# A change to a kernel

A Trainium2 kernel in raw Bass. Each change is traced through the code before it is run; then its result is given, and at the end why.

## The inputs

From the reference program:

~~~python
kernel_name = 'mk_gnn_preln_d4_gnn_r8_c6f7a5'
~~~

The reference program's inputs, by name, type and shape:

~~~text
x: float32 [6250, 96]
src: int32 [200000]
dst: int32 [200000]
edge_attr_32: float32 [200000, 32]
L0_gnn_W_in: float32 [96, 96]
L0_gnn_b_in: float32 [96]
L0_gnn_gcn_W: float32 [3, 96, 96]
L0_gnn_gcn_b: float32 [3, 96]
L0_gnn_W_out: float32 [96, 96]
L0_gnn_b_out: float32 [96]
L1_gnn_W1: float32 [96, 96]
L1_gnn_b1: float32 [96]
L1_gnn_a1: float32 [1]
L1_gnn_W2: float32 [96, 96]
L1_gnn_b2: float32 [96]
L2_gnn_mW1: float32 [128, 96]
L2_gnn_mb1: float32 [96]
L2_gnn_mW2: float32 [96, 96]
L2_gnn_mb2: float32 [96]
L2_gnn_gW1: float32 [128, 96]
L2_gnn_gb1: float32 [96]
L2_gnn_gW2: float32 [96, 1]
L2_gnn_gb2: float32 [1]
L2_gnn_uW1: float32 [192, 96]
L2_gnn_ub1: float32 [96]
L2_gnn_uW2: float32 [96, 96]
L2_gnn_ub2: float32 [96]
L2_gnn_ln_g: float32 [96]
L2_gnn_ln_b: float32 [96]
L3_gnn_qW: float32 [96, 96]
L3_gnn_kW: float32 [96, 96]
L3_gnn_vW: float32 [96, 96]
~~~

## The kernel

This version passes the check below. Parts that the changes do not touch are left out, as marked.

~~~python
from contextlib import ExitStack
import numpy as np
import concourse.bass as bass
from concourse import mybir
F32 = mybir.dt.float32
BF16 = mybir.dt.bfloat16
I32 = mybir.dt.int32
ALU = mybir.AluOpType
ACT = mybir.ActivationFunctionType
AX_X = mybir.AxisListType.X
N = 6250
E = 200000
D = 96
# ... lines 14 to 16 left out
P = 128
TILES = -(-N // P)
# ... lines 19 to 23 left out
CH = 125
STEPS = E // CH
U = 16
# ... lines 27 to 32 stand in the diff
TRASH = P
AROWS = 50 * P
assert AROWS >= N + TRASH
# ... lines 36 to 39 left out
PARTS = 3
HALF = (TILES + 1) // 2
GW = 3 * D
# ... lines 43 to 46 left out
C_ID, C_TRI, C_IOTA = 0, P, 2 * P
C_BEFORE = C_IOTA + GRP * P
C_TRASH = C_BEFORE + P
C_GRP = C_TRASH + 1
# ... lines 51 to 58 stand in the diff
    c[:, C_TRI:C_TRI + P] = np.triu(np.ones((P, P)))
    c[:, C_IOTA:C_IOTA + GRP * P] = np.arange(GRP * P)
    c[:, C_BEFORE:C_BEFORE + P] = np.tril(np.ones((P, P)), -1)
# ... lines 62 to 64 left out
def build(nc, x, src, dst, src_rows, dst_rows, edge_t, consts, weights, bias, gcn_b, scalars, gate_w, mg_edge, out):
    def dram(name, shape, dt=F32):
        return nc.dram_tensor(name, shape, dt, kind="Internal").ap()
    table = dram("table", (NPAD, D))
    table_mg = dram("table_mg", (NPAD, 2 * D))
# ... lines 70 to 77 stand in the diff
    def by_chunk(ap):
        return ap.rearrange("(p s) f -> p s f", p=CH)
    def by_tile(ap):
        return ap.rearrange("(t p) f -> p t f", p=P)
    with ExitStack() as ctx:
        def sb(name, shape, dt=F32):
            return ctx.enter_context(nc.sbuf_tensor(name, shape, dt))
        def ps(name, shape, dt=F32):
            return ctx.enter_context(nc.psum_tensor(name, shape, dt))
        def sem(name):
            return ctx.enter_context(nc.semaphore(name))
# ... lines 89 to 91 left out
        V = sb("V", [P, TILES, D])
        AGG = sb("AGG", [P, TILES, AW])
        G = sb("G", [P, 2, U, GW])
        A = sb("A", [P, 2, U, 2 * D])
        R = sb("R", [CH, 2, U, AW])
        M = sb("M", [CH, U, AW])
        EA = sb("EA", [P, 2, EG, CH])
        keep = sb("keep", [CH, STEPS])
        kp = sb("kp", [CH, 2, U])
        si = [sb(f"si{h}", [CH, U], I32) for h in (0, 1)]
        di = [sb(f"di{h}", [CH, U], I32) for h in (0, 1)]
        ai = [sb(f"ai{h}", [CH, U], I32) for h in (0, 1)]
        vi = [sb(f"vi{h}", [CH, U], BF16) for h in (0, 1)]
        cont = sb("cont", [CH, 1])
# ... lines 106 to 112 stand in the diff
        B = sb("B", [P, len(BIASES) + 3, D])
        gw2 = sb("gw2", [P, D])
        sc = sb("sc", [P, 2])
        BD = sb("BD", [P, EG, 2, D])
        hT = sb("hT", [D, 2, GRP * P])
        deg = sb("deg", [P, TILES])
# ... lines 119 to 125 stand in the diff
        scratch = AGG[:, :, :].rearrange("p t f -> p (t f)")
        dst_i = scratch[0:CH, 0:STEPS].bitcast(I32)
        dst_hi = scratch[0:CH, STEPS:2 * STEPS]
        dst_lo = scratch[0:CH, 2 * STEPS:3 * STEPS]
        OH = M[:, :, :].rearrange("p u f -> p (u f)")[:, 0:2 * GRP * P].rearrange("p (k n) -> p k n", k=2)
        g_flat = G[:, :, :, :].rearrange("p h u f -> p (h u f)")
        a_flat = A[:, :, :, :].rearrange("p h u f -> p (h u f)")
# ... lines 133 to 148 left out
        zeros_bf = a_flat[:, 0:TILES * P // 2].bitcast(BF16)
# ... lines 150 to 152 left out
        krow = V[:, :, :].rearrange("p t f -> p (t f)")[0:CH, 0:2 * U * CH].bitcast(I32).rearrange(
# ... lines 154 to 156 left out
        fill_zeros = g_flat[0:CH, 2304:2304 + FILL_W]
        gmg = [G[0:CH, h, :, 0:2 * D] for h in (0, 1)]
        p_tr = [ps(f"p_tr{k}", [P, 512]) for k in (0, 1)]
# ... lines 160 to 165 stand in the diff
        flags_ready = sem("flags_ready")
        flags_summed = sem("flags_summed")
        flag_ready = sem("flag_ready")
        cleared = sem("cleared")
        adj_cleared = sem("adj_cleared")
        fill_cleared = sem("fill_cleared")
# ... lines 172 to 189 left out
        hT_ready = sem("hT_ready")
        product = sem("product")
        product_used = sem("product_used")
        table_ready = sem("table_ready")
# ... lines 194 to 200 stand in the diff
        open_ready = sem("open_ready")
        edge_landed = [sem(f"edge_landed{h}") for h in (0, 1)]
        edge_product = sem("edge_product")
        edge_added = sem("edge_added")
        gelu_done = sem("gelu_done")
# ... lines 206 to 213 left out
        fill_landed = [sem(f"fill_landed{h}") for h in (0, 1)]
        heads_landed = sem("heads_landed")
        nodes_spread = sem("nodes_spread")
# ... lines 217 to 222 left out
        scattered = [[sem(f"scattered{n}_{a}") for a in range(ACCS)] for n in range(ATTEND + 1)]
# ... lines 224 to 227 left out
        sp_passed = sem("sp_passed")
        block = ctx.enter_context(nc.Block())
        def wait(eng, s, v):
            if not isinstance(v, int) or v > 0:
                eng.wait_ge(s, v)
        def first(i):
            return isinstance(i, int) and i == 0
# ... lines 235 to 246 left out
        def passed(eng, s):
            eng.sem_inc(s, 1)
# ... lines 249 to 255 left out
        def acc_steps(a):
            return len(range(a, U, ACCS))
# ... lines 258 to 261 left out
        def wait_scattered(eng, n, i, h):
            if not first(i):
                for a in range(ACCS):
                    eng.wait_ge(scattered[n][a], i * (32 * acc_steps(a)) + 16 * acc_steps(a) * (h - 1))
        at_batch = lambda i, h: bass.ds(i * (2 * U) + U * h, U)
# ... lines 267 to 269 left out
        def _(sp):
            def load(to, of, slow=False):
                sp.dma_start(to, of, allow_slow_non_contiguous=slow).then_inc(inputs_landed, 16)
            sp.wait_ge(keys_cleared, 4)
            for rows, to in ((src_c, key_s), (dst_c, key_d)):
                sp.dma_start(to[:, LAGS:LAGS + STEPS], rows).then_inc(keys_landed, 16)
                sp.dma_start(to[1:CH, 0:LAGS], rows[0:CH - 1, STEPS - LAGS:STEPS]).then_inc(keys_landed, 16)
                sp.dma_start(to[0:CH - 1, LAGS + STEPS:wide], rows[1:CH, 0:LAGS]).then_inc(keys_landed, 16)
# ... lines 278 to 292 left out
            def clear_sums():
                for a in range(ACCS):
                    sp.dma_start(acc_d[a].rearrange("(p t) f -> p (t f)", p=P),
                                 g_flat[:, 0:AROWS // P * AW]).then_inc(zeros_landed, 16)
            sp.wait_ge(cleared, 2)
            clear_sums()
            def put_table(k, to, of):
                sp.wait_ge(table_ready, k)
# ... lines 301 to 309 stand in the diff
            def sum_pass():
                def body(i, last=False):
                    for h in (0, 1):
                        sp.wait_ge(rows_landed[h], (i + 1) * (16 * U))
# ... lines 314 to 339 stand in the diff
                    if b == 0:
                        put_entries(0)
                    with sp.Fori(max(b * per, 1), (b + 1) * per) as i:
                        put_entries(i)
                for h in (0, 1):
                    sp.wait_ge(entry_stored[h], 16 * U * ITER)
            def load_blocks(n):
                def block_of(d, b):
                    for c, (lo, hi) in enumerate(((0, HALF), (HALF, TILES))):
# ... lines 349 to 353 left out
                if n == 0:
                    sp.wait_ge(adj_cleared, 16 * TILES)
                    sp.wait_ge(parts_ready, 1)
                tiles(sp, block_of, n)
            def scatter_pass(n, fast, stored):
                q = place(n, fast)
                key_rows = src_rows if n == ATTEND else dst_rows
                def lists(h, i):
                    load_src(h, i, lists_landed)
                    if not fast:
                        sp.dma_start(di[h][:, :], dst_c[:, at_batch(i, h)]).then_inc(lists_landed[h], 16)
# ... lines 365 to 377 stand in the diff
                if q:
                    sp.wait_ge(zeros_wanted, q)
                    clear_sums()
                lists(0, 0)
                lists(1, 0)
# ... lines 383 to 399 stand in the diff
                for a, to in enumerate((scratch, g_flat, a_flat)):
                    sp.dma_start(to[:, 0:TILES * AW].rearrange("p (t f) -> p t f", t=TILES),
# ... lines 402 to 428 left out
        def _(pool):
            pool.memset(g_flat, 0.0).then_inc(cleared, 1)
            pool.memset(a_flat[:, 0:TILES * P // 2], 0.0).then_inc(cleared, 1)
            def gather(to, of, at, s):
                pool.indirect_dma_start(out=to, out_offset=None, in_=of,
                                        in_offset=bass.IndirectOffsetOnAxis(ap=at, axis=0)).then_inc(s, 16)
            def scatter_some(to, of, at, last, s):
                pool.indirect_dma_start(out=to, out_offset=bass.IndirectOffsetOnAxis(ap=at, axis=0), in_=of,
                                        in_offset=None, bounds_check=last, oob_is_err=False).then_inc(s, 16)
# ... lines 438 to 444 stand in the diff
                            gather(G[0:CH, h, j, 0:2 * D], table_mg, si[h][:, j:j + 1], rows_landed[h])
                pool.wait_ge(table_stored, 16 * 2)
                turns(pool, body)
                for h in (0, 1):
                    pool.wait_ge(sums_stored[h], 16 * ITER)
                for t in range(TILES):
                    gather(AGG[:, t, 0:MW], run_m, ends[:, t:t + 1], ends_landed)
            def store_adjacency():
                pool.wait_ge(adj_cleared, 16 * TILES)
                with pool.Fori(0, ITER) as i:
# ... lines 455 to 460 left out
            def scatter_pass(n, fast, stored):
                q = place(n, fast)
                def gathers(h, i):
                    if not first(i):
                        pool.wait_ge(gathered_used[h], i + q * ITER)
                    pool.wait_ge(lists_landed[h], (i + (q * ITER + 1)) * (16 if fast else 32))
                    passed(pool, pool_passed)
                    of = table if n < CONVS else table_mg if n == GATE else table_q
# ... lines 469 to 472 left out
                def scatters(h, i):
                    pool.wait_ge(comb_ready, i * 2 + (1 + h + q * 2 * ITER))
                    passed(pool, pool_passed)
                    for j in range(U):
                        a = j % ACCS
                        before = i * (32 * acc_steps(a)) + 16 * (h * acc_steps(a) + j // ACCS)
                        if not isinstance(before, int) or before > 0:
                            pool.wait_ge(scattered[n][a], before)
                            passed(pool, pool_passed)
                        pool.indirect_dma_start(out=acc_d[a],
                                                out_offset=bass.IndirectOffsetOnAxis(ap=ai[h][:, j:j + 1], axis=0),
                                                in_=R[:, h, j, :], in_offset=None,
                                                compute_op=ALU.add).then_inc(scattered[n][a], 16)
# ... lines 486 to 495 stand in the diff
                scatters(0, 0)
                with pool.Fori(1, ITER) as i:
# ... lines 498 to 501 left out
                scatters(1, ITER - 1)
# ... lines 503 to 514 left out
        def _(pe):
# ... lines 516 to 520 left out
            at = {}
            def degrees():
                counts = p_e[0][:, 0:TILES]
                def count(i, h, first=False, last=False):
                    pe.wait_ge(onehot_ready, i * 2 + (1 + h))
                    for j in range(U):
                        mm = pe.matmul(counts, lo_bits[h][:, j, :], hi_bits[h][:, j, 0:TILES],
                                       start=first and j == 0, stop=last and j == U - 1)
                    mm.then_inc(onehot_used, 1)
                count(0, 0, first=True)
                count(0, 1)
                with pe.Fori(1, ITER - 1) as i:
                    count(i, 0)
                    count(i, 1)
                count(ITER - 1, 0)
                count(ITER - 1, 1, last=True)
                pe.wait_ge(deg_ready, 1)
                pe.matmul(p_mm[0][:, 0:TILES], C[:, C_TRI:C_TRI + P], deg[:, :], start=True, stop=True)
                pe.matmul(p_mm[1][:, 0:TILES], C[:, C_TRI + P - 1:C_TRI + P].to_broadcast((P, P)), deg[:, :],
                          start=True, stop=True).then_inc(cum_ready, 1)
            def dense(h_in, ws):
                at["stage"] += 1
                pe.wait_ge(nodes_ready, at["stage"])
                def turn(g):
                    k = at["turn"] + g
                    wait(pe, hT_ready, k - 1)
                    for t in range(GRP * g, min(GRP * g + GRP, TILES)):
                        o = (t - GRP * g) * P
                        mm = pe.transpose(p_tr[k % 2][0:D, o:o + P], h_in[:, t, 0:D], ident)
                    mm.then_inc(turned, 1)
                turn(0)
                for g in range(GROUPS):
# ... lines 553 to 555 left out
                    pe.wait_ge(hT_ready, k + 1)
                    for w in ws:
                        wait(pe, product_used, at["mm"] - 1)
                        for t in range(GRP * g, min(GRP * g + GRP, TILES)):
                            o = t - GRP * g
                            mm = pe.matmul(p_mm[at["mm"] % 2][:, o * D:(o + 1) * D],
                                           hT[:, k % 2, o * P:(o + 1) * P], W[:, WEIGHTS.index(w), :],
                                           start=True, stop=True)
                        mm.then_inc(product, 1)
                        at["mm"] += 1
                at["turn"] += GROUPS
            def close():
                for g in range(GROUPS):
                    pe.wait_ge(open_ready, g + 1)
                    wait(pe, product_used, at["mm"] - 1)
                    for t in range(GRP * g, min(GRP * g + GRP, TILES)):
                        o = t - GRP * g
                        mm = pe.matmul(p_mm[at["mm"] % 2][:, o * MW:(o + 1) * MW], OH[:, g % 2, o * P:(o + 1) * P],
                                       R[:, 1, U - 1, 0:MW], start=True, stop=True)
                    mm.then_inc(product, 1)
                    at["mm"] += 1
            def adjacency(n):
                pe.wait_ge(parts_ready, n + 1)
                def tile(d, b):
# ... lines 580 to 585 left out
                    for c, (lo, hi) in enumerate(((0, HALF), (HALF, TILES))):
                        pe.wait_ge(block_landed[b][c], landed)
                        for s in range(lo, hi):
                            mm = pe.matmul(p_e[b][:, 0:PARTS * D], blk[b][:, s * P:(s + 1) * P],
                                           parts[:, s, :, :].rearrange("p k f -> p (k f)"),
                                           start=s == 0, stop=s == TILES - 1)
                        mm.then_inc(block_used, 1)
                tiles(pe, tile, n)
            def edge_products(i, h):
                pe.wait_ge(edge_landed[h], i * 16 + 16)
                for g in range(U // EG):
                    wait(pe, edge_added, i * (2 * U // EG) + (h * U // EG + g - 1))
                    for c in (0, 1):
                        mm = pe.matmul(p_e[2 * (g % 2) + c][0:CH, 0:4 * D], EA[:, h, g, :],
                                       BD[:, 2 * c:2 * c + 2, :, :].rearrange("p a b f -> p (a b f)"),
# ... lines 601 to 610 stand in the diff
                def body(i):
                    for h in (0, 1):
                        if n == GATE:
                            edge_products(i, h)
                        pe.wait_ge(msg_ready, i * 2 + (1 + h + base))
                        wait(pe, comb_ready, i * 2 + (h + base))
                        for j in range(U):
                            mm = pe.matmul(p_c[j // 4][0:CH, (j % 4) * P:(j % 4) * P + width(n)], same[h][:, j, :],
                                           M[:, j, 0:width(n)], start=True, stop=True)
                        mm.then_inc(combined, 1)
                turns(pe, body)
            def way(fast):
# ... lines 623 to 643 left out
                dense(AGG, ["L2_gnn_mW2"])
                dense(H, ["uW1_x"])
                dense(V, ["uW1_a"])
                dense(T, ["L2_gnn_uW2"])
                dense(H, ["L3_gnn_qW", "L3_gnn_kW", "L3_gnn_vW"])
                scatter_pass(ATTEND, fast)
# ... lines 650 to 655 stand in the diff
                at["root"] += 1
                act.wait_ge(root_wanted, at["root"])
                act.activation(st[:, 1, :], st[:, 0, :], ACT.Sqrt).then_inc(root_ready, 1)
            def dense(n_w=1):
                for g in range(GROUPS):
                    k = at["turn"]
                    act.wait_ge(turned, k + 1)
                    if g >= 2:
                        act.wait_ge(product, at["mm"] + (g - 1) * n_w)
                    cols = min(GRP, TILES - GRP * g) * P
                    act.activation(hT[:, k % 2, 0:cols], p_tr[k % 2][0:D, 0:cols], ACT.Copy).then_inc(hT_ready, 1)
                    at["turn"] += 1
                at["mm"] += n_w * GROUPS
            def gate(i, h):
                act.wait_ge(logit_ready, i * 2 + (1 + h))
                act.activation(small[:, 1, 0:U], small[:, 0, 0:U], ACT.Sigmoid, bias=sc[0:CH, 1:2]
                               ).then_inc(gate_ready, 1)
# ... lines 673 to 683 stand in the diff
                base = place(n, fast) * 2 * ITER
                def body(i):
                    for h in (0, 1):
                        if n == GATE:
                            act.wait_ge(edge_added, i * (2 * U // EG) + (h + 1) * (U // EG))
                            act.activation(gmg[h], gmg[h], ACT.Gelu).then_inc(gelu_done, 1)
                            gate(i, h)
                        if n == ATTEND:
                            act.wait_ge(score_ready, i * 2 + (1 + h))
                            act.activation(M[:, :, D:AW], small[:, 1, :].rearrange("p (u e) -> p u e", u=U),
                                           ACT.Exp).then_inc(exp_ready, 1)
                        act.wait_ge(combined, i * 2 + (1 + h + base))
                        wait_scattered(act, n, i, h)
                        for k in range(U // 4):
                            cp = act.activation(R[:, h, 4 * k:4 * k + 4, 0:width(n)],
                                                p_c[k][0:CH, :].rearrange("p (u f) -> p u f", u=4)[:, :, 0:width(n)],
                                                ACT.Copy)
                        cp.then_inc(comb_ready, 1)
# ... lines 702 to 713 stand in the diff
                root()
                root()
# ... lines 716 to 736 left out
                act.activation(T[:, :, :], T[:, :, :], ACT.Gelu).then_inc(gelu_nodes, 1)
# ... lines 738 to 744 left out
        def _(dve):
            at = {}
# ... lines 747 to 755 left out
            dve.memset(key_d[:, LAGS:LAGS + STEPS], 0).then_inc(keys_cleared, 1)
            dve.memset(key_d[:, LAGS + STEPS:wide], 1 << 30).then_inc(keys_cleared, 1)
            dve.memset(BD[:, :, :, :], 0.0).then_inc(bd_cleared, 1)
# ... lines 759 to 768 left out
            dve.tensor_tensor(flags[:, 2:3], flags[:, 0:1], flags[:, 1:2], ALU.add).then_inc(flags_ready, 1)
            dve.wait_ge(flags_summed, 1)
            dve.tensor_copy(flag[:, :], p_mm[0][:, 0:1]).then_inc(flag_ready, 1)
# ... lines 772 to 826 left out
            def rsqrt(plus):
                at["root"] += 1
                dve.tensor_scalar(st[:, 0, :], st[:, 0, :], plus, None, ALU.add).then_inc(root_wanted, 1)
                dve.wait_ge(root_ready, at["root"])
                dve.reciprocal(st[:, 2, :], st[:, 1, :])
                dve.drain()
                dve.tensor_tensor(st[:, 1, :], st[:, 2, :], st[:, 2, :], ALU.mult)
                dve.drain()
                dve.tensor_tensor(st[:, 1, :], st[:, 1, :], st[:, 0, :], ALU.mult)
                dve.drain()
                dve.tensor_scalar(st[:, 1, :], st[:, 1, :], -0.5, 1.5, ALU.mult, ALU.add)
# ... lines 838 to 847 stand in the diff
                            dve.wait_ge(onehot_used, i * 2 + (h - 1))
                        dve.tensor_tensor(lo_bits[h][:, :, :],
                                          dst_lo[:, at_batch(i, h)].unsqueeze(2).to_broadcast([CH, U, P]),
                                          C[0:CH, C_IOTA:C_IOTA + P].unsqueeze(1).to_broadcast([CH, U, P]),
                                          ALU.is_equal)
                        dve.tensor_tensor(hi_bits[h][:, :, 0:TILES],
                                          dst_hi[:, at_batch(i, h)].unsqueeze(2).to_broadcast([CH, U, TILES]),
                                          C[0:CH, C_IOTA:C_IOTA + TILES].unsqueeze(1).to_broadcast([CH, U, TILES]),
                                          ALU.is_equal).then_inc(onehot_ready, 1)
                turns(dve, onehots)
                dve.wait_ge(onehot_used, 2 * ITER)
                dve.tensor_copy(deg[:, :], p_e[0][:, 0:TILES]).then_inc(deg_ready, 1)
                dve.drain()
                dve.tensor_copy(st[:, 0, :], deg[:, :])
                dve.tensor_scalar(has_in[:, :], deg[:, :], 0.0, None, ALU.is_gt)
                dve.drain()
                rsqrt(1.0)
# ... lines 865 to 873 stand in the diff
                dve.tensor_tensor(st[:, 3, :], st[:, 3, :], p_mm[0][:, 0:TILES], ALU.add)
                dve.drain()
                dve.tensor_scalar(ends[:, :], st[:, 3, :], -1.0, 0.0, ALU.add, ALU.max)
# ... lines 877 to 883 stand in the diff
                dve.drain()
                dve.tensor_scalar(st[:, 3, :], st[:, 3, :], 1.0 / D, None, ALU.mult)
                dve.drain()
                dve.tensor_tensor(to[:, :, :], of[:, :, :], per_node(st[:, 3, :]), ALU.subtract)
                dve.drain()
                dve.tensor_tensor(tmp[:, :, :], to[:, :, :], to[:, :, :], ALU.mult)
                dve.drain()
                dve.tensor_reduce(st[:, 0, :], tmp[:, :, :], AX_X, ALU.add)
# ... lines 892 to 901 left out
            def dense(tos, ready=False):
                if ready:
                    dve.sem_inc(nodes_ready, 1)
                for g in range(GROUPS):
                    for to in tos:
                        dve.wait_ge(product, at["mm"] + 1)
                        n_t = min(GRP, TILES - GRP * g)
                        dve.tensor_copy(to[:, GRP * g:GRP * g + n_t, 0:D],
                                        p_mm[at["mm"] % 2][:, 0:n_t * D].rearrange("p (t f) -> p t f", t=n_t)
                                        ).then_inc(product_used, 1)
                        at["mm"] += 1
                dve.drain()
            def add_feature(ap, name):
# ... lines 915 to 921 stand in the diff
                    dve.drain()
                    if k < PARTS - 1:
# ... lines 924 to 926 left out
                dve.sem_inc(parts_ready, 1)
                def tile(d, b):
                    dve.wait_ge(block_used, d * 2 + (n * TILES * 2 + 2))
                    dve.tensor_reduce(AGG[:, bass.ds(d, 1), 0:D].rearrange("p o f -> p (o f)"),
                                      p_e[b][:, 0:PARTS * D].rearrange("p (k f) -> p f k", k=PARTS), AX_X,
# ... lines 932 to 938 stand in the diff
                        rows = G[0:CH, h, EG * g + 2 * c:EG * g + 2 * c + 2, 0:2 * D]
                        add = dve.tensor_tensor(
# ... lines 941 to 947 stand in the diff
                dve.tensor_reduce(small[:, 0, 0:U], M[:, :, 0:D], AX_X, ALU.add).then_inc(logit_ready, 1)
                dve.wait_ge(gate_ready, i * 2 + (1 + h))
                dve.tensor_tensor(M[:, :, 0:D], hid[:, :, 0:D],
                                  small[:, 1, 0:U].unsqueeze(2).to_broadcast([CH, U, D]), ALU.mult)
                return dve.tensor_copy(M[:, :, D:MW], small[:, 1, 0:U].unsqueeze(2))
            def sum_pass():
# ... lines 954 to 961 stand in the diff
                            if j == 0:
                                wait(dve, sums_stored[h], i * 16)
                            op = dve.scalar_tensor_tensor(out=R[:, h, j, 0:MW], in0=before, scalar=kp[:, h, j:j + 1],
                                                          in1=M[:, j, 0:MW], op0=ALU.mult, op1=ALU.add)
                        op.then_inc(sums_ready[h], 1)
                turns(dve, body)
                def open_nodes(g):
                    if g >= 2:
                        dve.wait_ge(product, at["mm"] - 1)
                    dve.tensor_scalar(OH[:, g % 2, :], C[0:CH, C_IOTA:C_IOTA + GRP * P], lastg[:, g:g + 1],
                                      open_c[:, 0:1], ALU.is_equal, ALU.mult).then_inc(open_ready, 1)
# ... lines 973 to 978 left out
                for g in range(GROUPS):
                    if g + 1 < GROUPS:
                        open_nodes(g + 1)
                    dve.wait_ge(product, at["mm"] + 1)
                    n_t = min(GRP, TILES - GRP * g)
                    to = AGG[:, GRP * g:GRP * g + n_t, 0:MW]
                    dve.tensor_tensor(to, to, p_mm[at["mm"] % 2][:, 0:n_t * MW].rearrange("p (t f) -> p t f", t=n_t),
                                      ALU.add).then_inc(product_used, 1)
                    at["mm"] += 1
                dve.drain()
            def leaders(n, fast, i, h):
                q = place(n, fast)
                key = si[h] if n == ATTEND else di[h]
                dve.wait_ge(lists_landed[h], (i + (q * ITER + 1)) * (16 if fast else 32))
                dve.wait_ge(krow_landed[h], i * 16 + (q * ITER * 16 + 16))
                if not first(i):
                    dve.wait_ge(comb_ready, i * 2 + (h - 1 + q * 2 * ITER))
# ... lines 996 to 999 left out
                dve.tensor_tensor(stmp, same[h],
                                  C[0:CH, C_BEFORE:C_BEFORE + CH].unsqueeze(1).to_broadcast([CH, U, CH]), ALU.mult)
                dve.drain()
                dve.tensor_reduce(small[:, 2, 0:U], stmp, AX_X, ALU.max)
                dve.tensor_scalar(small[:, 3, 0:U], key[:, :], C[0:CH, C_TRASH:C_TRASH + 1], -1.0, ALU.subtract,
                                  ALU.mult)
                dve.drain()
                dve.tensor_tensor(small[:, 2, 0:U], small[:, 2, 0:U], small[:, 3, 0:U], ALU.mult)
                dve.drain()
# ... lines 1009 to 1015 stand in the diff
                        dve.drain()
                        dve.scalar_tensor_tensor(out=row, in0=G[0:CH, h, j - 1, D:3 * D] if j else carry,
                                                 scalar=kp[:, h, j:j + 1], in1=row, op0=ALU.mult, op1=ALU.add)
                    dve.drain()
                    dve.tensor_copy(carry, G[0:CH, h, U - 1, D:3 * D])
                q, k, v = (G[0:CH, h, :, c * D:(c + 1) * D] for c in range(3))
                dve.tensor_tensor(M[:, :, 0:D], q, k, ALU.mult)
# ... lines 1023 to 1032 left out
            def scatter_pass(n, fast):
                q = place(n, fast)
                if fast:
                    dve.wait_ge(nodes_spread, 16 * 2 * TILES)
# ... lines 1037 to 1040 left out
                def body(i):
                    for h in (0, 1):
                        leaders(n, fast, i, h)
                        dve.wait_ge(gathered[n][h], (i + 1) * (16 * U * (2 if n == ATTEND and not fast else 1)))
                        wait(dve, combined, i * 2 + (h + q * 2 * ITER))
# ... lines 1046 to 1052 stand in the diff
                        dve.sem_inc(msg_ready, 1)
                        dve.sem_inc(gathered_used[h], 1)
                turns(dve, body)
                dve.wait_ge(acc_landed, 16 * ACCS * (q + 1))
                for part in (g_flat, a_flat):
                    dve.tensor_tensor(scratch, scratch, part[:, 0:TILES * AW], ALU.add)
# ... lines 1059 to 1061 left out
            def way(fast):
                at.update(mm=0, root=0, table=0)
                def convolution(n, bias_name):
# ... lines 1065 to 1072 left out
                    dve.tensor_tensor(agg, agg, T[:, :, :], ALU.add)
                    dve.drain()
                    dve.tensor_tensor(agg, agg, per_node(dinv[:, :]), ALU.mult)
                    dve.drain()
                    add_feature(agg, bias_name)
                    dve.drain()
                def add_to_x(of):
                    dve.tensor_tensor(X[:, :, :], X[:, :, :], of, ALU.add)
# ... lines 1081 to 1087 stand in the diff
                dve.drain()
                dve.tensor_scalar(H[:, :, :], T[:, :, :], 0.0, None, ALU.max).then_inc(nodes_ready, 1)
                if not fast:
                    dve.memset(R[:, :, :, :], 0.0)
                for n in range(3):
                    convolution(n, str(n))
                    dve.scalar_tensor_tensor(out=H[:, :, :], in0=agg, scalar=0.0, in1=H[:, :, :], op0=ALU.max,
                                             op1=ALU.add).then_inc(nodes_ready, 1)
# ... lines 1096 to 1103 left out
                dve.scalar_tensor_tensor(out=H[:, :, :], in0=agg, scalar=0.0, in1=T[:, :, :], op0=ALU.max,
                                         op1=ALU.add).then_inc(nodes_ready, 1)
# ... lines 1106 to 1113 left out
                add_feature(V[:, :, :], "L2_gnn_gb1").then_inc(table_ready, 1)
# ... lines 1115 to 1144 left out
                dve.sem_inc(table_ready, 1)
# ... lines 1146 to 1156 left out
                dve.tensor_tensor(X[:, :, :], X[:, :, :], agg, ALU.add).then_inc(out_ready, 1)
# ... lines 1158 to 1190 left out
~~~

## The check

Each version is built for the chip and then run in the instruction-level simulator with its race detector on. The run must end, and the outputs must be finite and agree with the reference within bounds. A version can fail by a data race, a semaphore race, a deadlock, NaN or inf, wrong values, a read of memory that it has not written, or a refusal by the build. The simulator fills memory that was never written with NaN and refuses most reads of bytes that still belong to an earlier tile.

## Change 1, to the kernel above

~~~diff
--- before.py
+++ after.py
@@ -27,6 +27,8 @@
 ITER = STEPS // (2 * U)
 assert CH * STEPS == E and ITER * 2 * U == STEPS
 EG = 4
+BANKS = 8
+assert U == 2 * BANKS
 MW = D + 1
 AW = D + HEADS
 ACCS = 3
@@ -51,8 +53,7 @@
 C_W = C_GRP + GROUPS
 CONVS = 5
 GATE, ATTEND = CONVS, CONVS + 1
-FILL_DMAS = 25
-FILL_W = STEPS // FILL_DMAS * D
+FILL_W = STEPS // ITER * 2 * D
 def shape_constants():
     c = np.zeros((P, C_W), np.float32)
     c[:, C_ID:C_ID + P] = np.eye(P)
@@ -70,8 +71,7 @@
     table_q = dram("table_q", (NPAD, D))
     table_kv = dram("table_kv", (NPAD, 2 * D))
     run_m = dram("run_m", (E, MW))
-    fill_k = dram("fill_k", (E, D))
-    fill_v = dram("fill_v", (E, D))
+    fill_kv = dram("fill_kv", (2 * E, D))
     adj = dram("adj", (TILES << DHI, 1), BF16)
     adj_v = adj.rearrange("(d p s n) o -> d p (s n o)", d=TILES, p=P, n=P)
     acc_d = [dram(f"acc{a}", (AROWS, AW)) for a in range(ACCS)]
@@ -106,7 +106,7 @@
         heads = sb("heads", [CH, 1], I32)
         flags = sb("flags", [CH, 4])
         flag = sb("flag", [P, 1], I32)
-        starts = sb("starts", [P, TILES], I32)
+        starts = sb("starts", [P, 2, TILES], I32)
         small = sb("small", [CH, 4, U * HEADS])
         C = sb("C", [P, C_W])
         W = sb("W", [D, len(WEIGHTS), D])
@@ -119,7 +119,7 @@
         dinv = sb("dinv", [P, TILES])
         has_in = sb("has_in", [P, TILES])
         ends = sb("ends", [P, TILES], I32)
-        st = sb("st", [P, 6, TILES])
+        st = sb("st", [P, 5, TILES])
         lastg = sb("lastg", [CH, GROUPS])
         open_c = sb("open_c", [CH, 1])
         nxt = sb("nxt", [CH, 1], I32)
@@ -160,6 +160,7 @@
         p_mm = [ps(f"p_mm{k}", [P, 512]) for k in (0, 1)]
         p_c = [*p_tr, *p_mm]
         p_e = [ps(f"p_e{k}", [P, 512]) for k in range(4)]
+        p_h = [*p_e, *p_tr, *p_mm]
         inputs_landed = sem("inputs_landed")
         keys_cleared = sem("keys_cleared")
         keys_landed = sem("keys_landed")
@@ -194,7 +195,7 @@
         table_stored = sem("table_stored")
         idx_landed = [sem(f"idx_landed{h}") for h in (0, 1)]
         rows_landed = [sem(f"rows_landed{h}") for h in (0, 1)]
-        rows_used = [sem(f"rows_used{h}") for h in (0, 1)]
+        hidden_ready = sem("hidden_ready")
         sums_ready = [sem(f"sums_ready{h}") for h in (0, 1)]
         sums_stored = [sem(f"sums_stored{h}") for h in (0, 1)]
         ends_landed = sem("ends_landed")
@@ -301,9 +302,12 @@
                 sp.dma_start(by_tile(to), of).then_inc(table_stored, 16)
             def load_src(h, i, s):
                 sp.dma_start(si[h][:, :], src_c[:, at_batch(i, h)]).then_inc(s[h], 16)
-            def load_edges(h, i):
+            def load_edges(h, i, fast):
                 if not first(i):
-                    sp.wait_ge(edge_added, i * 8 + (4 * h - 4))
+                    if fast:
+                        sp.wait_ge(edge_product, i * 2 + (h - 1))
+                    else:
+                        sp.wait_ge(edge_added, i * 8 + (4 * h - 4))
                 passed(sp, sp_passed)
                 sp.dma_start(EA[:, h, :, :], edge_t[:, bass.ds(i * (2 * U // EG) + (U // EG) * h, U // EG), :]
                              ).then_inc(edge_landed[h], 16)
@@ -314,26 +318,26 @@
                         passed(sp, sp_passed)
                         if not last:
                             load_src(h, i + 1, idx_landed)
-                            load_edges(h, i + 1)
+                            load_edges(h, i + 1, True)
                         sp.wait_ge(sums_ready[h], i + 1)
                         passed(sp, sp_passed)
                         sp.dma_start(by_chunk(run_m)[:, at_batch(i, h), :], R[:, h, :, 0:MW]
                                      ).then_inc(sums_stored[h], 16)
                 for h in (0, 1):
                     load_src(h, 0, idx_landed)
-                    load_edges(h, 0)
+                    load_edges(h, 0, True)
                 with sp.Fori(0, ITER - 1) as i:
                     body(i)
                 body(ITER - 1, last=True)
             def store_adjacency():
-                for d in range(TILES):
-                    sp.dma_start(adj_v[d, :, 0:TILES * P], zeros_bf).then_inc(adj_cleared, 16)
+                fill_columns = by_chunk(fill_kv).rearrange("p s f -> p (s f)")
                 def put_entries(i):
                     for h in (0, 1):
                         wait(sp, entry_stored[h], i * (16 * U))
                         passed(sp, sp_passed)
                         sp.dma_start(ai[h][:, :], entry[:, at_batch(i, h)]).then_inc(entry_landed[h], 16)
                         sp.dma_start(vi[h][:, :], count_v[:, at_batch(i, h)]).then_inc(entry_landed[h], 16)
+                    sp.dma_start(fill_columns[:, bass.ds(i * FILL_W, FILL_W)], fill_zeros).then_inc(fill_cleared, 16)
                 per = LCOLS // (2 * U)
                 for b in range(STEPS // LCOLS):
                     sp.wait_ge(entries_ready, b + 1)
@@ -365,13 +369,12 @@
                     sp.dma_start(krow[:, h, :, :], key_rows[at_batch(i, h), :].unsqueeze(0).to_broadcast((CH, U, CH))
                                  ).then_inc(krow_landed[h], 16)
                     if n == GATE:
-                        load_edges(h, i)
+                        load_edges(h, i, False)
                 def fill(h, i):
                     wait(sp, gathered_used[h], i)
                     passed(sp, sp_passed)
-                    for c, of in enumerate((fill_k, fill_v)):
-                        sp.dma_start(G[0:CH, h, :, (1 + c) * D:(2 + c) * D], by_chunk(of)[:, at_batch(i, h), :]
-                                     ).then_inc(fill_landed[h], 16)
+                    sp.dma_start(G[0:CH, h, :, D:3 * D], by_chunk(fill_kv.rearrange("(e c) f -> e (c f)", c=2))[:, at_batch(i, h), :]
+                                 ).then_inc(fill_landed[h], 16)
                 sp.wait_ge(table_stored, 16 * stored)
                 if fast:
                     sp.wait_ge(nodes_spread, 16 * 2 * TILES)
@@ -383,17 +386,21 @@
                 if fast:
                     fill(0, 0)
                     fill(1, 0)
-                with sp.Fori(0, ITER - 1) as i:
+                def body(i):
                     for h in (0, 1):
                         sp.wait_ge(gathered[n][h], (i + 1) * (16 * U * (2 if n == ATTEND and not fast else 1)))
                         passed(sp, sp_passed)
                         sp.wait_ge(targets_ready, i * 2 + (1 + h + q * 2 * ITER))
                         passed(sp, sp_passed)
+                        for a in range(ACCS):
+                            wait(sp, scattered[n][a], i * (32 * acc_steps(a)) + 16 * acc_steps(a) * h)
+                        passed(sp, sp_passed)
                         lists(h, i + 1)
                         if fast:
-                            if h:
-                                fill(0, i + 1)
-                                fill(1, i + 1)
+                            fill(h, i + 1)
+                body(0)
+                with sp.Fori(1, ITER - 1) as i:
+                    body(i)
                 for a in range(ACCS):
                     sp.wait_ge(scattered[n][a], 16 * acc_steps(a) * 2 * ITER)
                 sp.wait_ge(comb_ready, 2 * ITER * (q + 1))
@@ -438,7 +445,8 @@
             def sum_pass():
                 def body(i):
                     for h in (0, 1):
-                        wait(pool, rows_used[h], i)
+                        if not first(i):
+                            pool.wait_ge(hidden_ready, i * (2 * BANKS) + (BANKS * (h - 1)))
                         pool.wait_ge(idx_landed[h], i * 16 + 16)
                         passed(pool, pool_passed)
                         for j in range(U):
@@ -486,10 +494,10 @@
                 pool.wait_ge(table_stored, 16 * stored)
                 pool.wait_ge(zeros_landed, 16 * ACCS * (q + 1))
                 if fast:
-                    pool.wait_ge(fill_cleared, 16 * 2 * FILL_DMAS)
+                    pool.wait_ge(fill_cleared, 16 * ITER)
                     for t in range(TILES):
-                        scatter_some(fill_k, V[:, t, :], starts[:, t:t + 1], E - 1, nodes_spread)
-                        scatter_some(fill_v, AGG[:, t, 0:D], starts[:, t:t + 1], E - 1, nodes_spread)
+                        for c, of in enumerate((V, AGG)):
+                            scatter_some(fill_kv, of[:, t, 0:D], starts[:, c, t:t + 1], 2 * E - 1, nodes_spread)
                     gather(carry, table_kv, heads[:, 0:1], heads_landed)
                 gathers(0, 0)
                 gathers(1, 0)
@@ -601,10 +609,24 @@
                                        start=True, stop=True)
                     mm.then_inc(edge_product, 1)
             def sum_pass():
+                pe.wait_ge(hT_ready, at["turn"])
+                pe.wait_ge(product_used, at["mm"])
                 def body(i):
                     for h in (0, 1):
-                        edge_products(i, h)
+                        pe.wait_ge(edge_landed[h], i * 16 + 16)
+                        for k in range(BANKS):
+                            wait(pe, gelu_done, i * (2 * BANKS) + (BANKS * (h - 1) + k + 1))
+                            mm = pe.matmul(p_h[k][0:CH, 0:4 * D], EA[:, h, k // 2, :],
+                                           BD[:, 2 * (k % 2):2 * (k % 2) + 2, :, :].rearrange("p a b f -> p (a b f)"),
+                                           start=True, stop=False)
+                        mm.then_inc(edge_product, 1)
+                        pe.wait_ge(rows_landed[h], (i + 1) * (16 * U))
+                        for k in range(BANKS):
+                            pe.matmul(p_h[k][0:CH, 0:4 * D].rearrange("p (a f) -> p a f", a=2), C[0:CH, C_ID:C_ID + CH],
+                                      G[0:CH, h, 2 * k:2 * k + 2, 0:2 * D], start=False, stop=True
+                                      ).then_inc(hidden_ready, 1)
                 turns(pe, body)
+                pe.wait_ge(gelu_done, 2 * BANKS * ITER)
                 close()
             def scatter_pass(n, fast):
                 base = place(n, fast) * 2 * ITER
@@ -650,6 +672,9 @@
             both_ways(pe, way)
         @block.scalar
         def _(act):
+            act.wait_ge(cleared, 2)
+            for d in range(TILES):
+                act.dma_start(adj_v[d, :, 0:TILES * P], zeros_bf).then_inc(adj_cleared, 16)
             act.wait_ge(inputs_landed, 16 * n_inputs)
             at = {}
             def root():
@@ -673,11 +698,12 @@
             def sum_pass():
                 def body(i):
                     for h in (0, 1):
-                        act.wait_ge(edge_added, i * (2 * U // EG) + (h + 1) * (U // EG))
                         wait(act, sums_ready[h], i)
-                        act.activation(A[0:CH, h, :, :], gmg[h], ACT.Gelu).then_inc(gelu_done, 1)
-                        act.wait_ge(gelu_done, i * 2 + (1 + h))
-                        act.sem_inc(rows_used[h], 1)
+                        for k in range(BANKS):
+                            act.wait_ge(hidden_ready, i * (2 * BANKS) + (BANKS * h + k + 1))
+                            act.activation(A[0:CH, h, 2 * k:2 * k + 2, :],
+                                           p_h[k][0:CH, 0:4 * D].rearrange("p (a f) -> p a f", a=2), ACT.Gelu
+                                           ).then_inc(gelu_done, 1)
                         gate(i, h)
                 turns(act, body)
             def scatter_pass(n, fast):
@@ -702,12 +728,6 @@
                 turns(act, body)
             def way(fast):
                 at.update(turn=0, mm=0, root=0)
-                if fast:
-                    act.wait_ge(cleared, 2)
-                    for of in (fill_k, fill_v):
-                        flat = by_chunk(of).rearrange("p s f -> p (s f)")
-                        for k in range(FILL_DMAS):
-                            act.dma_start(flat[:, k * FILL_W:(k + 1) * FILL_W], fill_zeros).then_inc(fill_cleared, 16)
                 def convolution(n):
                     if not fast:
                         scatter_pass(n, fast)
@@ -838,10 +858,9 @@
                 dve.drain()
                 dve.tensor_tensor(st[:, 2, :], st[:, 2, :], st[:, 1, :], ALU.mult)
                 dve.drain()
-            def degrees(fast):
+            def degrees():
                 dve.wait_ge(zeros_landed, 16 * ACCS)
-                if fast:
-                    dve.wait_ge(adj_cleared, 16 * TILES)
+                dve.wait_ge(adj_cleared, 16 * TILES)
                 def onehots(i):
                     for h in (0, 1):
                         if not first(i):
@@ -865,9 +884,9 @@
                 dve.tensor_copy(dinv[:, :], st[:, 2, :])
                 dve.wait_ge(cum_ready, 1)
                 dve.tensor_copy(st[:, 4, :], p_mm[1][:, 0:TILES])
-                dve.memset(st[:, 5, :], 1.0)
-                dve.drain()
-                dve.tensor_tensor_scan(st[:, 3, :], st[:, 5, :], st[:, 4, :], 0.0, ALU.mult, ALU.add)
+                dve.memset(st[:, 0, :], 1.0)
+                dve.drain()
+                dve.tensor_tensor_scan(st[:, 3, :], st[:, 0, :], st[:, 4, :], 0.0, ALU.mult, ALU.add)
                 dve.drain()
                 dve.tensor_tensor(st[:, 3, :], st[:, 3, :], st[:, 4, :], ALU.subtract)
                 dve.drain()
@@ -877,7 +896,10 @@
                 dve.tensor_scalar(st[:, 4, :], has_in[:, :], 1.0, -float(1 << 22), ALU.subtract, ALU.mult)
                 dve.tensor_tensor(st[:, 3, :], st[:, 3, :], deg[:, :], ALU.subtract)
                 dve.drain()
-                dve.tensor_tensor(starts[:, :], st[:, 3, :], st[:, 4, :], ALU.add)
+                dve.tensor_tensor(st[:, 3, :], st[:, 3, :], st[:, 4, :], ALU.add)
+                dve.drain()
+                for c in (0, 1):
+                    dve.tensor_scalar(starts[:, c, :], st[:, 3, :], 2.0, float(c), ALU.mult, ALU.add)
                 dve.drain()
             def norm(to, of, tmp, finish):
                 dve.tensor_reduce(st[:, 3, :], of[:, :, :], AX_X, ALU.add)
@@ -915,7 +937,7 @@
                 return dve.tensor_tensor(ap, ap, per_feature(name), ALU.add)
             def adjacency(n):
                 if n == 0:
-                    dve.wait_ge(fill_cleared, 16 * 2 * FILL_DMAS)
+                    dve.wait_ge(fill_cleared, 16 * ITER)
                 rest = T[:, :, :]
                 for k in range(PARTS):
                     dve.tensor_copy(parts[:, :, k, :], rest)
@@ -932,7 +954,7 @@
                                       ALU.add).then_inc(adj_used, 1)
                 tiles(dve, tile, n)
                 dve.drain()
-            def hidden(i, h, hid):
+            def add_edges(i, h):
                 for g in range(U // EG):
                     dve.wait_ge(edge_product, i * (2 * U // EG) + (h * U // EG + g + 1))
                     for c in (0, 1):
@@ -941,7 +963,7 @@
                             rows, rows, p_e[2 * (g % 2) + c][0:CH, 0:4 * D].rearrange("p (a f) -> p a f", a=2),
                             ALU.add)
                     add.then_inc(edge_added, 1)
-                dve.wait_ge(gelu_done, i * 2 + (1 + h))
+            def gated(i, h, hid):
                 dve.tensor_tensor(M[:, :, 0:D], hid[:, :, D:2 * D],
                                   gw2[0:CH, :].unsqueeze(1).to_broadcast([CH, U, D]), ALU.mult)
                 dve.drain()
@@ -954,8 +976,8 @@
                 def body(i):
                     for h in (0, 1):
                         dve.tensor_copy(kp[:, h, :], keep[:, at_batch(i, h)])
-                        dve.wait_ge(rows_landed[h], (i + 1) * (16 * U))
-                        hidden(i, h, A[0:CH, h, :, :])
+                        dve.wait_ge(gelu_done, i * (2 * BANKS) + (BANKS * (h + 1)))
+                        gated(i, h, A[0:CH, h, :, :])
                         for j in range(U):
                             before = R[:, h, j - 1, 0:MW] if j else R[:, 1 - h, U - 1, 0:MW]
                             dve.drain()
@@ -1009,7 +1031,7 @@
                 dve.tensor_tensor(ai[h][:, :], small[:, 2, 0:U], key[:, :], ALU.add).then_inc(targets_ready, 1)
             def attend(i, h, fast):
                 if fast:
-                    dve.wait_ge(fill_landed[h], i * 32 + 32)
+                    dve.wait_ge(fill_landed[h], i * 16 + 16)
                     dve.tensor_copy(kp[:, h, :], keep[:, at_batch(i, h)])
                     for j in range(U):
                         row = G[0:CH, h, j, D:3 * D]
@@ -1046,7 +1068,9 @@
                         if n < CONVS:
                             op = dve.tensor_copy(M[:, :, 0:D], G[0:CH, h, :, 0:D])
                         elif n == GATE:
-                            op = hidden(i, h, gmg[h])
+                            add_edges(i, h)
+                            dve.wait_ge(gelu_done, i * 2 + (1 + h))
+                            op = gated(i, h, gmg[h])
                         else:
                             op = attend(i, h, fast)
                         dve.drain()
@@ -1081,7 +1105,7 @@
                     dve.drain()
                 if fast:
                     find_repeats()
-                degrees(fast)
+                degrees()
                 norm(H, X, V, lambda: relu_nodes(H))
                 dense([T])
                 add_feature(T[:, :, :], "L0_gnn_b_in")
~~~

### Trace

1. Hunks in order.
- Constants: `BANKS = 8`; `FILL_DMAS` removed; `FILL_W = STEPS // ITER * 2 * D`.
- DRAM: `fill_k`, `fill_v` merge into `fill_kv (2E, D)`.
- SBUF: `starts` becomes [P,2,TILES]; `st` drops to 5 rows.
- PSUM: `p_h` names all 8 banks.
- Semaphores: `rows_used` replaced by `hidden_ready`.
- SP: `load_edges` takes `fast`; the `adj` clear leaves; the `fill_kv` clear joins `put_entries`; `fill` is one DMA; the scatter loop gains `scattered` waits, `fill(h, i+1)` per half, and a peeled trip 0.
- Pool: `sum_pass` waits on `hidden_ready`; `fill_cleared` count; scatters into `fill_kv`.
- PE: `sum_pass` accumulates edge product and gathered rows in `p_h[k]`.
- ACT: `adj` clear at the top; Gelu from PSUM per bank; old fill clear removed.
- DVE: `degrees` waits on `adj_cleared` always; `st[:, 0]` holds ones; `starts` doubled; `hidden` split; new counts.

2. Sizes. STEPS = 1600, ITER = 50, FILL_W = 32·192 = 6144. `by_chunk(fill_kv)` has 3200·96 = 307200 columns per partition, and 50·6144 = 307200, so the clear covers it exactly. `fill_zeros = g_flat[0:CH, 2304:2304 + FILL_W]` ends at 8448; `g_flat` holds 2·16·288 = 9216 floats, so the slice is in bounds.

3. Does `fill_zeros` overlap live data? Before, FILL_W = 64·96 = 6144, the same value. The region is unchanged, but the reads now come later, in `put_entries`, where DVE's `find_repeats` is producing entries. The aliases of `g_flat` stand in lines 133 to 152, left out. DVE `adjacency(0)` waits `fill_cleared >= 16 * ITER` before writing `parts`. `put_entries` runs for i = 0 and then up to `STEPS // LCOLS * per`; the trailing wait `16 * U * ITER` fixes this at 50 trips, giving 800. The counts agree. The source is ordered after Pool's memset by `sp.wait_ge(cleared, 2)`. The one-hot buffers of `degrees` are defined in left-out lines; in the old code DVE's `degrees` carried no `fill_cleared` wait, so they already ran unordered against those reads.

4. `adj` clear on ACT: it follows `act.wait_ge(cleared, 2)`, 49 DMAs give 784. Pool's `store_adjacency`, SP's `load_blocks(0)` and DVE's `degrees` wait for that count. It now runs on both ways, and DVE waits on both before reusing `a_flat`. On the fast way `find_repeats` precedes that wait; it did so before as well, when the clear came from SP. The clear now starts earlier, which only shortens the overlap in time; its body is left out.

5. PE `sum_pass` entry. All 8 banks are overwritten. `hT_ready >= at["turn"]` closes ACT's reads of `p_tr`, `product_used >= at["mm"]` closes DVE's reads of `p_mm`. `p_e[0..1]` were read by DVE in `adjacency`; later `dense` stages wait on `nodes_ready`, which DVE raises after those reads and a drain.

6. Bank reuse. PE waits `gelu_done >= 16i + 8(h-1) + k + 1`. At i=0, h=0 the value is k−7 ≤ 0, skipped provided `turns` peels trip 0 as an int; its body is left out, and `first(i)` in its callers points to that. At i=0, h=1: k+1, the Gelu of bank k in half 0. At i=1, h=0: 9+k, bank k of half 1. At i=49, h=1: 785+k. Exit waits 800 before `close()` writes `p_mm`. Each bank is read before it is rewritten.

7. Accumulation. Each bank gets `start=True` over 384 fp32 columns, then `start=False` over the same columns. The Trainium skill, "PSUM — Partial Sum Buffer", states that a first matmul clears bits in its own bank only, so eight open groups in eight banks are independent. Bank k uses `EA[:, h, k // 2]`, `BD` half k%2, and rows 2k:2k+2 = EG·g + 2c with g = k//2, c = k%2, as in the old add. The identity is [125,125], the moving operand [125,2,192] fp32 from SBUF, the output a contiguous [125,2,192]: out = I·G, legal shapes.

8. ACT waits `hidden_ready >= 16i + 8h + k + 1`, raised by each second matmul; matmuls complete in order. It writes `A[h]` after `sums_ready[h] >= i`, raised after DVE's reads of `A[h]` in trip i−1. DVE waits `gelu_done >= 16i + 8(h+1)`, all eight slices. Cycle test: ACT gate(i,h) needs DVE's logit, which needs only those Gelus; PE's half h+1 needs Gelus issued before the gate. Nothing loops back.

9. Pool rewrites `G[h]` after `hidden_ready >= 16i + 8(h-1)`: i=1, h=0 gives 8, the last read of G[0] in trip 0; i=1, h=1 gives 16. SP reloads `EA[h]` for trip i after `edge_product >= 2i + h − 1`: 1 for (1,0), 2 for (1,1), one increment per half on the last edge matmul. SP's prior wait on `rows_landed[h]` still guards `si[h]`. Trip 0 of `EA` and `G` keeps its earlier ordering. DVE no longer touches G here, so dropping its `rows_landed` wait is harmless.

10. Scatter loop on SP. With acc_steps 6, 5, 5, the new wait is the count of scatters before batch (i,h): 0 skipped at (0,0), 16·steps at (0,1). Pool issues `scatters(0, 0)` after `comb_ready`, which needs msg(0,0) only. `targets_ready` for (i,h) already follows DVE's wait in lines 996 to 999 or ACT's; scatters of the preceding batch need combine of that batch, whose lists and fill SP issued earlier. `fill(h, i+1)` waits `gathered_used[h] >= i+1`, DVE finishing (i,h), needing `fill(h,i)`, already issued. On the fast way q for ATTEND must be 0 for that count, as the unchanged wait assumes. No deadlock. `fill_landed` is one DMA per trip: `16i + 16` matches, and the next fill is issued only after use.

11. Layout. `starts[c] = 2·start + c`, so K lands on row 2e, V on 2e+1; the view `(e c) f -> e (c f)` gives [K|V] into G columns D:3D. Empty nodes: (0−1)·(−2²²) adds 2²²; doubled about 8.8M, below 2²⁴, exact, and above 2E−1, so skipped. V has width D, so `0:D` is whole. Offsets `starts[:, c, t:t+1]` are [P,1] int32.

12. `st[:, 0]` is read by `rsqrt` before drains, then set to ones, drained, scanned; `dinv` comes from row 2. No printed line uses row 5. The in-place add and the following `tensor_scalar` are separated by a drain.

13. Slow way: `add_edges`, the `gelu_done` wait and `gated` reproduce the old order with old counts.

14. Weighing. No fault follows from the printed lines. The riskiest new access is PE overwriting `p_h[k]` while ACT reads it, closed by `wait(pe, gelu_done, i * (2 * BANKS) + (BANKS * (h - 1) + k + 1))`. Residual risk lies in the later `fill_zeros` reads against left-out aliases, and in SP's register use for the added loop waits. The forecast is a pass.

Verdict before the run: it passes the check (chance of passing: 66 in 100).

### Result

The version failed with a data race.

~~~text
RaceCondition: Single-core race (core 0)
WRITE(M) without proper synchronization with prior op READ(M) which is DVE instruction #2070, but this WRITE is only synchronized with DVE instructions through #2069.
Prior Instruction I-18395 : DVE TensorScalarPtr out=[dt.float32@R_set+1500:[[3200, 125], [1, 97]]] in=[dt.float32@R_set+1400:[[3200, 125], [1, 97]], dt.float32@kp_set+15:[[32, 125], [1, 1]], dt.float32@M_set+1500:[[1600, 125], [1, 97]]] op0=AluOpType.mult reverse0=False op1=AluOpType.add reverse1=False apply_transpose=False is_tensor_scalar_addr=False is_scalar_tensor_tensor=True is_tensor_tensor_scan=False negate_second_output=False  update:S[sums_ready0]++1
Current Instruction I-18398 : DVE TensorTensor wait:S[gelu_done]>=16 out=[dt.float32@M_set:[[1600, 125], [100, 16], [1, 96]]] in=[dt.float32@A_set+3168:[[6144, 125], [192, 16], [1, 96]], dt.float32@gw2_set:[[96, 125], [0, 16], [1, 96]]] op=AluOpType.mult 
~~~

## Trying a fix

DVE's `TensorTensor`, waiting on `gelu_done` >= 16, is the first write of `M` in `gated` for (0,1): 16·0 + 8·(1+1) = 16. The prior reader, DVE #2070, is the j = 15 `scalar_tensor_tensor` of (0,0): it reads `M` at 15·100 = 1500 and updates `sums_ready0`. Its preceding `dve.drain()` covers only #2069. Formerly `hidden` issued adds after that reader; `edge_added` led to ACT's Gelu and back through `gelu_done`, proving the reader complete. The change moved the addition to PE and dropped that chain; half 1's Gelus in trip 0 need no DVE completion from half 0. The repair must order reader before writer at every half boundary. A drain in `sum_pass` does that; GATE keeps `add_edges` and its chain. In the j loop, `dve.drain()` already separates steps.

~~~diff
--- before.py
+++ after.py
@@ -978,4 +978,5 @@
                         dve.tensor_copy(kp[:, h, :], keep[:, at_batch(i, h)])
                         dve.wait_ge(gelu_done, i * (2 * BANKS) + (BANKS * (h + 1)))
+                        dve.drain()
                         gated(i, h, A[0:CH, h, :, :])
                         for j in range(U):
~~~

The drain follows the last `scalar_tensor_tensor` of the preceding half and precedes the next write of `M`, including across loop trips. It changes no count or space and waits only for DVE work already issued, so it adds no cycle. The remaining risk is a second fault hidden behind this one, in the closing nodes, the merged fill path or the new `scattered` waits; their printed counts agree, so a pass is more likely than not. Chance of passing: 77 in 100.

The patched version passed the check.

The run confirms that `dve.drain()` before `gated` closes the race under the detector; the patched version was not run on a chip. It cures the fault by ordering each half's first write of `M` after the preceding half's last read; at (0,0) no earlier half needs it. One statement in the try is false: "half 1's Gelus in trip 0 need no DVE completion from half 0". ACT issues them after `gate(0, 0)`, which waits for half 0's `logit_ready`; that increment precedes the last read of `M`.

## Why change 1 failed

The rule comes from the message: a DVE write over bytes that an earlier DVE instruction reads, and that the writing instruction does not itself read, must be synchronized with that read, by a drain or a semaphore chain; program order alone does not count. The old chain protected `M` because DVE issued the counted adds after the read. The new chain reaches back only to `logit_ready`, issued before it. Harm on a chip is unsettled: the Trainium skill, "VectorE: DVE Perf Modes", reports measured stale data for a same-engine read-after-write, while this is a write after a read.

The trace in hindsight. No step visited `M`. Step 8 stated "DVE waits `gelu_done >= 16i + 8(h+1)`, all eight slices", checking only that the wait covers ACT's writes of `A`. Step 9 closed with "DVE no longer touches G here, so dropping its `rows_landed` wait is harmless". Neither asked what else the removed add block and its `edge_added` increment had ordered.

The printed code showed the gap: following the new `gelu_done` back to its latest DVE source gives `logit_ready` of the previous half, and that half's loop reads `M[:, j, 0:MW]` afterwards, with no drain after j = 15.

Step 14's "No fault follows from the printed lines" is therefore false. The counts in steps 2, 6, 9, 10 and 11 recount correctly.

To carry over. When a change moves work off DVE and re-sources a semaphore that DVE waits on, follow the new chain back to its latest DVE instruction. Then check that every buffer DVE rewrites after that wait is still ordered after DVE's own last read of it, by a drain, by that chain or by another semaphore chain.
